# A change to a kernel

A Trainium2 kernel in raw Bass. Each change is traced through the code before it is run; then its result is given, and at the end why.

## The inputs

From the reference program:

~~~python
kernel_name = 'mk_xattn_ffn_d1_seqx_r8_ae4e09'
~~~

The reference program's inputs, by name, type and shape:

~~~text
x: float32 [8, 128, 128]
ctx_1024: float32 [8, 128, 128]
L0_xattn_wq: float32 [128, 128]
L0_xattn_bq: float32 [128]
L0_xattn_wk: float32 [128, 128]
L0_xattn_bk: float32 [128]
L0_xattn_wv: float32 [128, 128]
L0_xattn_bv: float32 [128]
L0_xattn_wo: float32 [128, 128]
L0_xattn_bo: float32 [128]
L0_ffn_norm_scale: float32 [128]
L0_ffn_gate_w: float32 [32, 128]
L0_ffn_gate_b: float32 [32]
L0_ffn_w1: float32 [32, 256, 128]
L0_ffn_b1: float32 [32, 256]
L0_ffn_w2: float32 [32, 128, 128]
L0_ffn_b2: float32 [32, 128]
~~~

## The kernel

This version passes the check below. Parts that the changes do not touch are left out, as marked.

~~~python
from contextlib import ExitStack
import numpy as np
import concourse.bass as bass
from concourse import mybir
F32 = mybir.dt.float32
BF16 = mybir.dt.bfloat16
I32 = mybir.dt.int32
U32 = mybir.dt.uint32
ALU = mybir.AluOpType
ACT = mybir.ActivationFunctionType
AX = mybir.AxisListType
P = 128
B = 8
D = 128
H = 16
DK = D // H
G = 4
HP = H // 2
E = 32
K = 4
FF = 128
TOK = B * P
C = 64
UNITS = 64
TILES = 48
# ... lines 26 to 34 left out
PARTS = ((0, 1), (1, 4), (4, 8))
ROW = D + 4
# ... lines 37 to 42 left out
C_NEXT, C_HALF, C_PART, C_MASK = C_PAIR + 1, C_PAIR + 2, C_PAIR + 3, C_PAIR + 4
C_BQ, C_BK, C_BV, C_END = C_MASK + 4, C_MASK + 8, C_MASK + 9, C_MASK + 11
C_BQF = C_MASK + 10
GH = H // G
SLOTS = 3
# ... lines 48 to 51 left out
def shape_constants(bq, bk, bv):
# ... lines 53 to 66 left out
    c[:, C_MASK:C_MASK + GH] = p[:, None] // DK % GH == np.arange(GH)[None, :]
    c[p, C_BQ + p // DK % GH] = bq
    c[:, C_BK] = bk
    c[:, C_BV] = bv
    c[:, C_BQF] = bq
    return c
def blank_rows():
    r = np.zeros((C, E, ROW), np.float32)
    r[:, :, D] = K * TOK + C * np.arange(E)[None, :] + np.arange(C)[:, None]
    return r
def build(nc, x, ctxT, wqkvT, woT, bo, scale, gateT, gate_b, w12T, b12, blank, consts, out):
    ctx = ExitStack()
    def sb(name, shape, dt=F32):
        return ctx.enter_context(nc.sbuf_tensor(name, shape, dt))
    def sem(name):
        return ctx.enter_context(nc.semaphore(name))
    with ctx:
        routed = nc.dram_tensor("routed", (E * TOK, ROW), F32, kind="Internal").ap()
        returned = nc.dram_tensor("returned", (K * TOK + C * E + TILES * P, D), F32, kind="Internal").ap()
        x_sb = sb("x_sb", [P, B, D])
        xbo = sb("xbo", [P, B, D])
        cT_all = sb("cT_all", [P, B, P])
        yT_all = sb("yT_all", [P, B, P])
        wqkv_sb = sb("wqkv_sb", [P, 3 * D])
        wo_sb = sb("wo_sb", [P, D])
        bo_sb = sb("bo_sb", [P, D])
        sc_sb = sb("sc_sb", [P, D])
        gate_sb = sb("gate_sb", [P, E])
        gb_sb = sb("gb_sb", [P, E])
        g_sb = sb("g_sb", [P, E])
        cst = sb("cst", [P, C_END])
# ... lines 98 to 105 stand in the diff
        tri_bf = sb("tri_bf", [P, P], BF16)
        sel = sb("sel", [P, GH, P], BF16)
        id_bf = sb("id_bf", [P, P], BF16)
        less_base = sb("less_base", [P, E], BF16)
        bo_full = sb("bo_full", [P, D])
        ones_bf = sb("ones_bf", [P, P], BF16)
        ones_f = sb("ones_f", [P, P])
        ident = cst[:, C_ID:C_ID + P]
# ... lines 114 to 122 left out
        v_ext = sb("v_ext", [P, 2, H, 32])
# ... lines 124 to 130 left out
        rden = sb("rden", [P, H, 1])
# ... lines 132 to 146 left out
        rows = sb("rows", [P, SLOTS, K, ROW])
# ... lines 148 to 179 left out
        aside = sb("aside", [P, TILES])
        xt = sb("xt", [P, TILES, ROW])
        xtT = sb("xtT", [P, 2, 2, P])
        glu = sb("glu", [P, 2, 2, FF])
        lin = sb("lin", [P, 2, 2, FF])
        sg = sb("sg", [P, 2, 2, FF])
        gs = sb("gs", [P, 2, 2, FF])
        hid = sb("hid", [P, 2, 2, FF])
        hidT = sb("hidT", [P, 2, 2, P])
        dest_all = sb("dest_all", [P, TILES], U32)
        fin = w12_sb[:, :, :].rearrange("p e c -> p (e c)")[:, 0:B * K * D].rearrange("p (b k d) -> p b k d", b=B, k=K)
        acc = y_all
        y_slots = [pT[:, i // 2, 1, 2 * (i % 2):2 * (i % 2) + 2, :] for i in range(U)]
        scores = [ctx.enter_context(nc.psum_tensor(f"scores{i}", [P, 1024], F32)) for i in range(2)]
# ... lines 194 to 206 stand in the diff
        qa_mm = sem("qa_mm")
        qb_mm = sem("qb_mm")
        kT_mm = sem("kT_mm")
        v_mm = sem("v_mm")
        qa_done = sem("qa_done")
        qb_done = sem("qb_done")
        kT_done = sem("kT_done")
        max_done = [sem("max_done0"), sem("max_done1")]
        split_done = [sem("split_done0"), sem("split_done1")]
        bo_mm = sem("bo_mm")
        bo_done = sem("bo_done")
# ... lines 218 to 221 left out
        ln_ld = sem("ln_ld")
        wo_ld = sem("wo_ld")
        ffw_ld = sem("ffw_ld")
        bias_ld = sem("bias_ld")
        filled = sem("filled")
        const_set = sem("const_set")
        pool_set = sem("pool_set")
        st1_done = sem("st1_done")
        mv1_done = sem("mv1_done")
        pool_turn = sem("pool_turn")
        dve_turn = sem("dve_turn")
# ... lines 233 to 240 stand in the diff
        yT_done = sem("yT_done")
        v_done = sem("v_done")
        x_ld = [sem(f"x_ld{i}") for i in range(3)]
        c_ld = [sem(f"c_ld{i}") for i in range(3)]
        s_mm = [sem("s_mm0"), sem("s_mm1")]
# ... lines 246 to 255 left out
        x2_done = sem("x2_done")
# ... lines 257 to 327 left out
        def load_kept(engine, b):
            src = returned[0:K * TOK, :].rearrange("(b p k) d -> b p k d", k=K, p=P)
            engine.dma_start(fin[:, b, :, :], src[b]).then_inc(fin_ld[b], 16)
# ... lines 331 to 333 left out
        def weighted_sum(engine, bs):
            engine.wait_ge(w_done, 1)
            engine.wait_ge(xr_done, B)
            for k in range(K):
                for b in bs:
# ... lines 339 to 341 left out
                        engine.wait_ge(fin_ld[b], 16)
                    engine.scalar_tensor_tensor(out=acc[:, b, :], in0=fin[:, b, k, :], scalar=w_all[:, b, k:k + 1],
                                                in1=acc[:, b, :] if k else xr[:, b, :],
                                                op0=ALU.mult, op1=ALU.add).then_inc(acc_done[b], 1)
        @block.sync
# ... lines 347 to 355 stand in the diff
            sp.dma_start(gate_sb[:, :], gateT).then_inc(wo_ld, 16)
            sp.dma_start(b_sb[:, :], b12).then_inc(bias_ld, 16)
            sp.dma_start(routed.rearrange("(e r) c -> r e c", e=E)[0:C], blank).then_inc(filled, 16)
            sp.wait_ge(c_ld[2], 16)
            sp.wait_ge(wo_ld, 32)
            for j in range(B):
                e0, e1 = j * E // B, (j + 1) * E // B
                sp.dma_start(w12_sb[:, e0:e1, :], w12T[:, e0:e1, :]).then_inc(ffw_ld, 16)
            sp.wait_ge(tab_done, 1)
            row_a = table(sp, mybir.EngineType.SP, 1, 0, 4, E * TOK - C)
            for i in range(SLOTS):
                sp.wait_ge(sent[i], 16 * K * len(range(i, B, SLOTS)))
            for q in range(PAIRS):
                d = q - SINGLES
                if d >= 0:
                    if d == 0:
                        sp.wait_ge(tab_done, 3)
                    row_d = table(sp, mybir.EngineType.SP, 1, FIRST + 4 * d, 4, E * TOK - C)
                    row_q = row_d[0:2]
                else:
                    if q % 2 == 0 and q:
                        row_a = table(sp, mybir.EngineType.SP, 1, 2 * q, 4, E * TOK - C)
                    row_q = row_a[2 * (q % 2):2 * (q % 2) + 2]
                if q >= U:
                    sp.wait_ge(xa_ld[q % U], fetched(q - U))
                for h in range(2):
                    landed = first_ld if q == 0 and h == 0 else xa_ld[q % U]
                    sp.dma_start(xt[0:C, 2 * q + h, :], routed[bass.ds(row_q[h], C), :]).then_inc(landed, 16)
                if q % 2 == 1 and q < SINGLES - 1:
                    load_starts(sp, (q + 1) // 2)
                if d >= 0:
                    if d >= 2:
                        sp.wait_ge(xb_ld[d % 2], 32 * (d // 2))
                    for h in range(2):
                        sp.dma_start(xt[C:P, 2 * q + h, :], routed[bass.ds(row_d[2 + h], C), :]).then_inc(xb_ld[d % 2], 16)
            for i in range(len(ITEMS) - U, len(ITEMS)):
                sp.wait_ge(back[i % U], sent_back(i))
            for b in (0, 2, 4, 6):
                load_kept(sp, b)
            for b in (0, 2, 4, 6):
                store_out(sp, b)
            sp.wait_ge(out_st, 16 * B)
        @block.gpsimd
        def _(pool):
# ... lines 400 to 438 stand in the diff
                pool.wait_ge(filled, 16)
                pool.sem_inc(pool_turn, 1)
                for k in ks:
                    pool.indirect_dma_start(
                        out=routed, out_offset=bass.IndirectOffsetOnAxis(ap=pos[:, r % SLOTS, k:k + 1], axis=0),
                        in_=rows[:, r % SLOTS, k, :], in_offset=None).then_inc(sent[r % SLOTS], 16)
            def root(c):
# ... lines 446 to 449 left out
                pool.tensor_scalar(ve2[:, :], mv2[:, 1:2], 1.0 + EPS, EPS * EPS, ALU.mult, ALU.add).then_inc(ve2_done, 1)
                pool.wait_ge(ve2_done, c + 1)
                pool.tensor_tensor(rs2[:, :], ve2[:, :], half_neg[:, 0:1], ALU.pow).then_inc(rs2_done, 1)
            def write_codes(r):
# ... lines 454 to 456 left out
                pool.tensor_copy(rows[:, r % SLOTS, :, D], cst[:, C_CODE + K * r:C_CODE + K * (r + 1)]).then_inc(code_set, 1)
            def add_counts(r):
                pool.wait_ge(rank_mm, r + 1)
                pool.tensor_tensor(m_sum[:, :], m_sum[:, :], m_bf[:, :], ALU.add).then_inc(msum_done, 1)
                pool.wait_ge(code_set, r + 1)
            for s in range(B):
# ... lines 463 to 468 stand in the diff
                    scatter(e, range(K))
            write_codes(B - 3)
            write_codes(B - 2)
            add_counts(B - 3)
# ... lines 473 to 483 left out
            for i, tiles in enumerate(ITEMS):
# ... lines 485 to 487 left out
                for h, t in enumerate(tiles):
                    pool.indirect_dma_start(
                        out=returned, out_offset=bass.IndirectOffsetOnAxis(ap=dest_all[:, t:t + 1], axis=0),
                        in_=y_slots[i % U][:, h, :], in_offset=None).then_inc(back[i % U], 16)
        @block.scalar
# ... lines 493 to 498 stand in the diff
            def copy(dst, src):
                return act.activation(dst, src, ACT.Copy)
            def by_row(src):
                return src.rearrange("p (b s) -> p b s", s=P)
            def take_y(i, src):
                lo, hi = PARTS[i]
                act.wait_ge(yT_mm, i + 1)
                copy(yT_all[:, lo:hi, :], by_row(src)).then_inc(yT_done, 1)
            def take_q(src):
                act.wait_ge(qa_mm, 1)
                for j in range(GH // 2):
                    act.activation(qm[:, 4:8, j, :], by_row(src), ACT.Identity, bias=cst[:, C_BQ + j:C_BQ + j + 1],
                                   scale=cst[:, C_MASK + j:C_MASK + j + 1]).then_inc(qa_done, 1)
            def take_k(i, src):
                lo, hi = PARTS[i]
                act.wait_ge(kT_mm, i + 1)
# ... lines 515 to 522 stand in the diff
                               ACT.Exp, scale=float(DK) ** -0.5).then_inc(exp_done[half], 1)
            take_y(0, bank[0][:, 0:P])
            act.wait_ge(cst_ld, 16)
            take_k(0, bank[4][:, 0:P])
            def take_x2(c):
                act.wait_ge(tmp_done, c + 1)
                copy(x2[:, c, :], wo_ps).then_inc(x2_done, 1)
            def write_rows(c):
                if c >= SLOTS:
                    act.wait_ge(sent[c % SLOTS], 16 * K * (c // SLOTS))
                act.wait_ge(rs2_done, c + 1)
                act.activation(rows[:, c % SLOTS, :, 0:D], tmp[:, None, :].to_broadcast([P, K, D]), ACT.Copy,
                               scale=rs2[:, 0:1]).then_inc(rows_done, 1)
            def take_on(c):
                act.wait_ge(onT_mm, c + 1)
                copy(onT[:, :], onT_ps).then_inc(onT_done, 1)
            def take_o(b):
                act.wait_ge(pv_mm, b + 1)
                copy(oT[:, :, :], bank[7]).then_inc(oT_done, 1)
            def take_t(c, src):
                act.wait_ge(tT_mm, c + 1)
                copy(tT[:, :], src).then_inc(tT_done, 1)
            for s in range(B):
# ... lines 546 to 550 left out
                if b >= 0:
                    exp_half(1, b)
                act.wait_ge(mT_mm[0], a + 1)
                copy(mT_sb[0:64, :], mT_ps[0][0:64, :]).then_inc(mT_done[0], 1)
                if s == 0:
# ... lines 556 to 579 stand in the diff
            take_t(B - 2, tT_late)
            take_x2(B - 2)
            write_rows(B - 2)
            take_on(B - 1)
            take_t(B - 1, tT_late)
            take_x2(B - 1)
            write_rows(B - 1)
# ... lines 587 to 592 left out
            def take_rows(i):
                act.wait_ge(xtT_mm, i + 1)
                n = len(ITEMS[i])
                copy(xtT[:, i % 2, 0:n, :], bank[4 + i % 2][:, 0:n * P].rearrange("p (h s) -> p h s", h=n)).then_inc(xtT_done, 1)
            def pstep(i):
# ... lines 598 to 600 left out
                if i >= 1:
                    for h in range(len(ITEMS[i - 1])):
                        act.wait_ge(hidT_mm, BEFORE[i - 1] + h + 1)
                        copy(hidT[:, 1 - par, h, :], bank[6 + h][:, 0:P]).then_inc(hidT_done, 1)
# ... lines 605 to 610 left out
                if i >= 1:
# ... lines 612 to 615 left out
                    copy(y_slots[(i - 1) % U][:, 0:n, :],
# ... lines 617 to 641 left out
            for i, b in enumerate(PE_ROWS):
                act.wait_ge(weighed_mm, i + 1)
                copy(acc[:, b, :], bank[i][:, 0:D]).then_inc(acc_done[b], K)
                store_out(act, b)
        @block.tensor
        def _(pe):
            def busy(k, b=7):
# ... lines 649 to 655 stand in the diff
                for b in range(lo, hi):
                    ins = pe.transpose(dst[:, (b - lo) * P:(b - lo + 1) * P], y_all[:, b, :], ident)
                ins.then_inc(yT_mm, 1)
            def project_k(i, dst):
                lo, hi = PARTS[i]
                pe.wait_ge(c_ld[i], 16)
                pe.matmul(dst, wqkv_sb[:, D:2 * D], cT_all[:, lo:hi, :], start=True, stop=True).then_inc(kT_mm, 1)
            def project_q(i, dst):
                lo, hi = PARTS[i]
# ... lines 665 to 671 stand in the diff
                return pe.matmul(bank[g][:, j * P:(j + 1) * P], qm[group(g), r, j, :], kT_sb[group(g), r, :],
                                 start=True, stop=True)
            def shift(g, j):
                pe.matmul(bank[g][:, j * P:(j + 1) * P], sel[group(g), j, :], mT_sb[group(g), :], start=True, stop=False)
            def shifted(g, r, j):
                return pe.matmul(bank[g][:, j * P:(j + 1) * P], kT_sb[group(g), r, :], qm[group(g), r, j, :],
                                 start=False, stop=True)
            def scores_block(half, row_plain, row_shifted):
                mine, other = (2 * half, 2 * half + 1), (2 - 2 * half, 3 - 2 * half)
                last = None
                for i in range(2 * GH):
                    if row_plain is not None and i < GH:
                        for g in mine:
                            last = plain(g, row_plain, i)
                        if i == GH - 1:
                            last.then_inc(s_mm[half], 1)
# ... lines 688 to 695 left out
            def weigh_values(half, par):
                for g in range(2):
                    for j in range(GH):
                        ins = pe.matmul(bank[7][32 * j:32 * j + 32, (2 * half + g) * P:(2 * half + g + 1) * P],
                                        v_ext[:, par, GH * (2 * half + g) + j, :], pT[:, half, g, j, :], start=True, stop=True)
                return ins
            def turn_max(half, r):
                pe.wait_ge(split_done[half], r + 1)
                pe.matmul(mT_ps[half][64 * half:64 * half + 64, :], mx[:, 2 * half:2 * half + 2, :], id_bf[:, :],
                          start=True, stop=True).then_inc(mT_mm[half], 1)
            def turn_on(c):
# ... lines 707 to 712 stand in the diff
            def rank(e):
                pe.wait_ge(m_done, e + 1)
                pe.wait_ge(msum_done, e + 2)
                pe.matmul(rank_ps, tri_bf[:, :], m_bf[:, :], start=True, stop=False)
                pe.matmul(rank_ps, ones_bf[:, :], m_sum[:, :], start=False, stop=True).then_inc(rank_mm, 1)
# ... lines 718 to 722 left out
            def turn_t(c, dst):
                pe.wait_ge(tmp_done, c + 1)
                pe.transpose(dst, tmp[:, :], ident).then_inc(tT_mm, 1)
# ... lines 726 to 729 left out
            project_k(0, bank[4][:, 0:P])
            pe.wait_ge(cst_ld, 16)
            turn_y(0, bank[0])
            busy(1)
            project_q(0, bank[2][:, 0:P]).then_inc(qb_mm, 1)
            busy(2)
            for s in range(B):
                a, b, c, e = s, s - 1, s - 2, s - 3
                if s == 0:
                    pe.wait_ge(kT_done, 1)
                    pe.wait_ge(qb_done, 1)
                if s == 1:
# ... lines 742 to 748 stand in the diff
                    pe.wait_ge(exp_done[0], b + 1)
                    pe.wait_ge(mT_done[1], b + 1)
                scores_block(0, a, b if b >= 0 else None)
                if s == 0:
                    scores_block(1, 0, None)
# ... lines 754 to 765 stand in the diff
                    if b >= 1:
                        pe.wait_ge(oT_done, b)
                    pe.wait_ge(v_done, b + 2 if b + 2 < B else B)
                    weigh_values(0, b % 2)
                if c >= 0:
                    if c >= 1:
                        pe.wait_ge(g_done, c)
                        project_o(c)
                if s >= 1:
                    turn_max(0, a)
# ... lines 776 to 814 stand in the diff
            pe.wait_ge(mT_done[1], B)
            turn_on(B - 2)
            scores_block(0, None, B - 1)
            pe.wait_ge(onT_done, B - 1)
            rank(B - 3)
            pe.wait_ge(g_done, B - 2)
            project_o(B - 2)
# ... lines 822 to 825 left out
            turn_t(B - 2, tT_late)
            busy(1, 3)
            turn_o(B - 1)
            gate(B - 2, g_late)
            busy(2, 3)
            pe.wait_ge(plhot_done, B - 2)
            turn_on(B - 1)
            pe.wait_ge(x2_done, B - 1)
            busy(2, 3)
            project_o(B - 1)
            rank(B - 2)
            busy(4, 3)
            turn_t(B - 1, tT_late)
            busy(2, 3)
            pe.wait_ge(g_done, B - 1)
            gate(B - 1, g_late)
            busy(5, 3)
# ... lines 843 to 848 left out
            busy(9)
# ... lines 850 to 852 left out
            def turn_rows(i):
# ... lines 854 to 862 left out
                for h, t in enumerate(ITEMS[i]):
                    ins = pe.transpose(bank[4 + i % 2][:, h * P:(h + 1) * P], xt[:, t, 0:D], ident)
                ins.then_inc(xtT_mm, 1)
            def bias(dst, t, cols):
# ... lines 867 to 869 left out
                pe.matmul(dst[0:C, :], oh_unit[:, t:t + 1].to_broadcast([P, C]), bias_tab[:, cols], start=True, stop=False)
                pe.matmul(dst[C:P, :], hot_b.to_broadcast([P, C]), bias_tab[:, cols], start=True, stop=False)
            def product(dst, t, src, cols):
                q, h = t // 2, t % 2
                w_b = wb[:, q - SINGLES, h, cols] if q >= SINGLES else w12_sb[:, t, cols]
                pe.matmul(dst[0:C, :], src[:, 0:C], w12_sb[:, bass.ds(first_of[t], 1), cols], start=False, stop=True)
                return pe.matmul(dst[C:P, :], src[:, C:P], w_b, start=False, stop=True)
            def pstep(i):
                par = i % 2
                if i < len(ITEMS):
# ... lines 880 to 886 left out
                    for h, t in enumerate(tiles):
                        dst = bank[par][:, h * 2 * FF:(h + 1) * 2 * FF]
                        bias(dst, t, slice(0, 2 * FF))
                        ins = product(dst, t, xtT[:, par, h, :], slice(0, 2 * FF))
# ... lines 891 to 908 left out
                if i >= 1:
                    if i >= 3:
                        pe.wait_ge(ysb_done, i - 2)
                    for h, t in enumerate(ITEMS[i - 1]):
                        dst = bank[3 - par][:, h * D:(h + 1) * D]
                        bias(dst, t, slice(2 * FF, 2 * FF + D))
                        pe.wait_ge(hidT_done, BEFORE[i - 1] + h + 1)
# ... lines 916 to 922 stand in the diff
            first_of = table(pe, mybir.EngineType.PE, 0, 0, 4, E - 1)
            busy(10)
            turn_rows(0)
            for i in range(len(ITEMS) + 1):
                pstep(i)
            busy(20)
# ... lines 929 to 932 left out
            for i, b in enumerate(PE_ROWS):
                pe.matmul(bank[i][:, 0:D], ident, xr[:, b, :], start=True, stop=False)
            busy(24)
            for i, b in enumerate(PE_ROWS):
# ... lines 937 to 941 left out
        def _(dve):
            dve.memset(ones_bf[:, :], 1.0).then_inc(const_set, 1)
            dve.memset(ones_f[:, :], 1.0).then_inc(const_set, 1)
            def stats(lo, hi):
                for b in range(lo, hi):
                    dve.bn_stats(st1[:, b, :], x_sb[:, b, :]).then_inc(st1_done, 1)
            def variance(lo, hi):
                for b in range(lo, hi):
                    dve.wait_ge(st1_done, b + 1)
                    dve.bn_aggr(mv1[:, b, :], st1[:, b, :]).then_inc(mv1_done, 1)
                dve.wait_ge(mv1_done, hi)
                dve.tensor_scalar(ve1[:, lo:hi], mv1[:, lo:hi, 1], EPS, None, ALU.add).then_inc(ve1_done, 1)
            def normalise(i):
                dve.wait_ge(rs1_done, i + 1)
                for b in range(*PARTS[i]):
                    dve.tensor_scalar(y_all[:, b, :], x_sb[:, b, :], mv1[:, b, 0:1], rs1[:, b:b + 1],
                                      ALU.subtract, ALU.mult).then_inc(y_done, 1)
            def take_q(r, src, js):
                shape = [P, js.stop - js.start, P]
                dve.scalar_tensor_tensor(out=qm[:, r, js, :], in0=src[:, None, :].to_broadcast(shape),
                                         scalar=cst[:, C_BQF:C_BQF + 1],
                                         in1=cst[:, C_MASK + js.start:C_MASK + js.stop, None].to_broadcast(shape),
                                         op0=ALU.add, op1=ALU.mult).then_inc(qb_done, 1)
# ... lines 965 to 973 stand in the diff
            take_q(0, bank[2][:, 0:P], slice(0, GH))
            normalise(1)
            dve.tensor_copy(id_bf[:, :], ident).then_inc(const_set, 1)
            dve.tensor_scalar(sel[:, :, :], cst[:, C_IOTA:C_IOTA + GH, None].to_broadcast([P, GH, P]),
                              cst[:, C_PAIR:C_PAIR + 1], -1.0, ALU.is_equal, ALU.mult).then_inc(const_set, 1)
            def row_max(half, r):
                mine = slice(2 * half, 2 * half + 2)
                dve.wait_ge(s_mm[half], r + 1)
# ... lines 982 to 986 left out
                dve.tensor_tensor(mx_parts[:, mine, 0:GH, 0], mx_words[:, mine, 0:GH], mx_parts[:, mine, 0:GH, 1],
                                  ALU.subtract).then_inc(split_done[half], 1)
            def row_counts(e):
                dve.wait_ge(hot_done, e + 1)
                dve.wait_ge(msum_done, e + 2)
                with nc.allow_low_precision(reason="sums of at most four zeros and ones are exact"):
                    dve.tensor_reduce(m_bf[:, :], hot[:, :, :].rearrange("p k e -> p e k"), AX.X,
                                      ALU.add).then_inc(m_done, 1)
            def row_stats(c):
                dve.wait_ge(wo_mm, c + 1)
                dve.bn_stats(st2[:, :], wo_ps).then_inc(st2_done, 1)
                dve.wait_ge(st2_done, c + 1)
                if c >= 1:
                    dve.wait_ge(ve2_done, c)
                dve.bn_aggr(mv2[:, :], st2[:, :]).then_inc(mv2_done, 1)
            def row_scaled(c):
                dve.wait_ge(mv2_done, c + 1)
                if c >= 1:
                    dve.wait_ge(tT_mm, c)
                    dve.wait_ge(rows_done, c)
                dve.scalar_tensor_tensor(out=tmp[:, :], in0=wo_ps, scalar=mv2[:, 0:1],
                                         in1=sc_sb[:, :], op0=ALU.subtract, op1=ALU.mult).then_inc(tmp_done, 1)
            def row_places(e):
                dve.wait_ge(rank_mm, e + 1)
                dve.tensor_tensor(pl_hot[:, :, :], hot[:, :, :], rank_ps[:, None, :].to_broadcast([P, K, E]),
# ... lines 1012 to 1015 left out
                with nc.allow_low_precision(reason="row numbers below 2**15 are exact"):
                    dve.tensor_reduce(pos[:, e % SLOTS, :], pl_hot[:, :, :], AX.X, ALU.add).then_inc(pos_done, 1)
            def row_values(b):
                o16 = bank[4].rearrange("p (h d) -> p h d", h=H)
                dve.wait_ge(o_mm, b + 1)
                dve.reciprocal(rden[:, :, :], o16[:, :, DK:DK + 1]).then_inc(rden_done, 1)
# ... lines 1022 to 1024 left out
                dve.tensor_tensor(on[:, :].rearrange("p (h d) -> p h d", h=H), o16[:, :, 0:DK],
                                  rden[:, :, :].to_broadcast([P, H, DK]), ALU.mult).then_inc(on_done, 1)
            def row_choice(c, src):
                dve.wait_ge(gate_mm, c + 1)
                dve.wait_ge(rs2_done, c + 1)
                dve.scalar_tensor_tensor(out=g_sb[:, :], in0=src, scalar=rs2[:, 0:1], in1=gb_sb[:, :],
                                         op0=ALU.mult, op1=ALU.add).then_inc(g_done, 1)
# ... lines 1032 to 1036 left out
                dve.wait_ge(topi_done, c + 1)
                dve.tensor_tensor(hot[:, :, :], cst[:, None, C_IOTA:C_IOTA + E].to_broadcast([P, K, E]),
                                  topi[:, 0:K, None].to_broadcast([P, K, E]), ALU.is_equal).then_inc(hot_done, 1)
            dve.wait_ge(pool_set, 4)
            for s in range(B):
# ... lines 1042 to 1047 stand in the diff
                    for r in range(4, 8):
# ... lines 1049 to 1060 stand in the diff
                        take_q(r, bank[5][:, (r - 1) * P:r * P], slice(0, GH))
                    dve.wait_ge(x_ld[2], 16)
# ... lines 1063 to 1071 stand in the diff
                if c >= 0:
                    row_choice(c, g_ps)
            row_counts(B - 3)
            row_places(B - 3)
            row_stats(B - 2)
            row_scaled(B - 2)
# ... lines 1078 to 1080 left out
            row_stats(B - 1)
            row_places(B - 2)
            row_scaled(B - 1)
# ... lines 1084 to 1086 left out
            dve.tensor_tensor(ew[:, :, :], top[:, :, 0:K], top[:, :, 0:1].to_broadcast([P, B, K]),
                              ALU.subtract).then_inc(wsub_done, 1)
            dve.wait_ge(cnt_mm, 1)
            dve.tensor_scalar(share[:, :], bank[7][0:UNITS, 0:E], 1.0 / C, 0.5 / C - 0.5 - 1.0 / C, ALU.mult,
                              ALU.add).then_inc(plan_step, 1)
            dve.tensor_copy(cnt[:, :], bank[7][0:UNITS, 0:E]).then_inc(plan_step, 1)
            dve.wait_ge(plan_step, 2)
            dve.tensor_scalar(whole[:, :], share[:, :], ROUND, None, ALU.add).then_inc(plan_step, 1)
            dve.wait_ge(plan_step, 3)
            dve.tensor_scalar(nt[:, :], whole[:, :], -ROUND, 0.0, ALU.add, ALU.max).then_inc(plan_step, 1)
            dve.wait_ge(plan_step, 4)
            dve.tensor_tensor_scan(incl[:, :], ones_e[:, :], nt[:, :], 0.0, ALU.mult, ALU.add).then_inc(plan_step, 1)
            dve.wait_ge(plan_step, 5)
            dve.tensor_tensor(excl[:, :], incl[:, :], nt[:, :], ALU.subtract).then_inc(plan_step, 1)
            dve.tensor_scalar(past[:, :], incl[:, :], cst[0:UNITS, C_P:C_P + 1], None, ALU.is_le).then_inc(plan_step, 1)
            dve.wait_ge(plan_step, 7)
            dve.tensor_reduce(ecol[:, :], past[:, :], AX.X, ALU.add).then_inc(plan_step, 1)
# ... lines 1104 to 1106 left out
            dve.tensor_scalar(e_hot[:, :], cst[0:UNITS, C_IOTA:C_IOTA + E], plan[:, 0:1], None,
                              ALU.is_equal).then_inc(plan_step, 1)
            dve.wait_ge(plan_step, 10)
            dve.tensor_tensor_reduce(out=junk[:, 0, :], in0=e_hot[:, :], in1=excl[:, :], scale=1.0, scalar=0.0,
                                     op0=ALU.mult, op1=ALU.add, accum_out=base_i[:, :]).then_inc(plan_step, 1)
            dve.tensor_tensor_reduce(out=junk[:, 1, :], in0=e_hot[:, :], in1=cnt[:, :], scale=1.0, scalar=0.0,
                                     op0=ALU.mult, op1=ALU.add, accum_out=cnt_i[:, :]).then_inc(plan_step, 1)
            dve.wait_ge(plan_step, 12)
            dve.tensor_scalar(a_i[:, :], base_i[:, :], cst[0:UNITS, C_NEXT:C_NEXT + 1], -float(C), ALU.subtract,
                              ALU.mult).then_inc(plan_step, 1)
            dve.tensor_scalar(m_i[:, :], cnt_i[:, :], -float(C), 0.0, ALU.add, ALU.max).then_inc(plan_step, 1)
# ... lines 1118 to 1120 left out
            dve.scalar_tensor_tensor(out=plan[:, 1:2], in0=plan[:, 0:1], scalar=float(TOK), in1=r0_i[:, :],
                                     op0=ALU.mult, op1=ALU.add).then_inc(plan_step, 1)
            dve.tensor_tensor(plan[:, 2:3], a_i[:, :], r0_i[:, :], ALU.subtract).then_inc(plan_step, 1)
            dve.tensor_tensor(plan[:, 3:4], cnt_i[:, :], r0_i[:, :], ALU.subtract).then_inc(plan_step, 1)
            dve.wait_ge(plan_step, 18)
            dve.tensor_tensor(diag[:, :, :], cst[0:UNITS, None, C_ID:C_ID + UNITS].to_broadcast([UNITS, 4, UNITS]),
                              plan[:, :, None].to_broadcast([UNITS, 4, UNITS]), ALU.mult).then_inc(diag_done, 1)
# ... lines 1128 to 1131 left out
            dve.tensor_scalar(oh_unit[:, :], bank[6][:, 0:UNITS], cst[:, C_PART:C_PART + 1], None,
# ... lines 1133 to 1138 left out
            for part, units in ((slice(0, C), slice(0, TILES)), (slice(C, P), slice(TILES, UNITS))):
                low, high = (bank[6][part, a * UNITS:(a + 1) * UNITS][:, units] for a in (2, 3))
                n = units.stop - units.start
                dve.tensor_scalar(inv[part, 0, 0:n], low, cst[part, C_HALF:C_HALF + 1], None, ALU.is_gt).then_inc(inv_done, 1)
                dve.tensor_scalar(inv[part, 1, 0:n], high, cst[part, C_HALF:C_HALF + 1], None,
                                  ALU.is_le).then_inc(inv_done, 1)
            dve.wait_ge(inv_done, 5)
            dve.tensor_tensor(inv[0:C, 2, :], inv[0:C, 0, :], inv[0:C, 1, :], ALU.max).then_inc(inv_done, 1)
            dve.tensor_tensor(inv[C:P, 2, 0:DOUBLE], inv[C:P, 0, 0:DOUBLE], inv[C:P, 1, 0:DOUBLE],
                              ALU.max).then_inc(inv_done, 1)
            dve.wait_ge(inv_done, 7)
            dve.wait_ge(btab_set, 6)
            dve.tensor_tensor(aside[0:C, :], inv[0:C, 2, :], cst[0:C, C_DUMMY:C_DUMMY + TILES], ALU.mult).then_inc(aside_done, 1)
            dve.tensor_tensor(aside[C:P, FIRST:TILES], inv[C:P, 2, 0:DOUBLE], cst[C:P, C_DUMMY + FIRST:C_DUMMY + TILES],
                              ALU.mult).then_inc(aside_done, 1)
            dve.wait_ge(aside_done, 2)
            dve.wait_ge(x2_done, B)
            for b in range(B):
                dve.bn_stats(st3[:, b, :], x2[:, b, :]).then_inc(st3_done, 1)
            for b in range(B):
# ... lines 1159 to 1161 left out
            dve.tensor_scalar(ve3[:, :], mv3[:, :, 1], EPS, None, ALU.add).then_inc(ve3_done, 1)
            dve.wait_ge(ew_done, 1)
            dve.tensor_reduce(sw[:, :], ew[:, :, :], AX.X, ALU.add).then_inc(sw_done, 1)
# ... lines 1165 to 1167 left out
            dve.tensor_tensor(w_all[:, :, :], ew[:, :, :], rsw[:, :, None].to_broadcast([P, B, K]),
                              ALU.mult).then_inc(w_done, 1)
            def pstep(i):
# ... lines 1171 to 1174 left out
                dve.tensor_tensor(dest_all[:, t:t + n], xt[:, t:t + n, D], aside[:, t:t + n], ALU.max).then_inc(code_done, 1)
                dve.wait_ge(h_mm, i + 1)
                dve.tensor_scalar(glu[mine], hb[:, :, 0:FF], LIMIT, None, ALU.min).then_inc(glu_done, 1)
                dve.tensor_scalar(lin[mine], hb[:, :, FF:2 * FF], LIMIT, -LIMIT, ALU.min, ALU.max).then_inc(lin_done, 1)
# ... lines 1179 to 1183 left out
                dve.scalar_tensor_tensor(out=hid[mine], in0=lin[mine], scalar=1.0, in1=gs[mine],
                                         op0=ALU.add, op1=ALU.mult).then_inc(hid_done, 1)
            def residual(b):
                if b == 0:
                    dve.wait_ge(rs3_done, 1)
                    dve.tensor_scalar(a3[:, :], rs3[:, :], 1.0, None, ALU.add).then_inc(a3_done, 1)
                    dve.tensor_tensor(c3[:, :], mv3[:, :, 0], rs3[:, :], ALU.mult).then_inc(a3_done, 1)
                    dve.wait_ge(a3_done, 2)
                dve.tensor_scalar(xr[:, b, :], x2[:, b, :], a3[:, b:b + 1], c3[:, b:b + 1],
                                  ALU.mult, ALU.subtract).then_inc(xr_done, 1)
# ... lines 1194 to 1200 left out
def kernel(x, ctx_1024, L0_xattn_wq, L0_xattn_bq, L0_xattn_wk, L0_xattn_bk, L0_xattn_wv, L0_xattn_bv,
# ... lines 1202 to 1205 left out
    w1 = np.asarray(L0_ffn_w1).reshape(E, FF, 2, D)
    b1 = np.asarray(L0_ffn_b1).reshape(E, FF, 2).transpose(0, 2, 1).reshape(E, 2 * FF)
    b2 = np.asarray(L0_ffn_b2)
    arrays = {
        "x": np.asarray(x).reshape(B, P, D).transpose(1, 0, 2),
        "ctxT": np.asarray(ctx_1024).reshape(TOK, D).T,
# ... lines 1212 to 1215 left out
        "w12T": np.concatenate([w1.transpose(3, 0, 2, 1).reshape(D, E, 2 * FF),
# ... lines 1217 to 1229 left out
~~~

## The check

Each version is built for the chip and then run in the instruction-level simulator with its race detector on. The run must end, and the outputs must be finite and agree with the reference within bounds. A version can fail by a data race, a semaphore race, a deadlock, NaN or inf, wrong values, a read of memory that it has not written, or a refusal by the build. The simulator fills memory that was never written with NaN and refuses most reads of bytes that still belong to an earlier tile. The race detector takes semaphore waits and drains, with what follows from them, as order. Queue order serves between TensorE's matmuls and transposes, except in the row-tile case below; on another engine it does not order a compute instruction's write after an earlier compute instruction's read, whatever the distance. It also counts as data races, when nothing orders them, two engines on one PSUM bank and 32-partition quadrant, reads included; two matmuls from different row tiles of one tiling mode into one bank and quadrant; and two Pool instructions in which different Q7 cores both read or both write the same 16 partitions, the cores being counted from each operand's start partition. A wait on an engine's compute instruction covers its earlier compute instructions. Most reads of SBUF or PSUM bytes last written under another tensor's name are refused, padding included.

## Change 1, to the kernel above

~~~diff
--- before.py
+++ after.py
@@ -98,8 +98,7 @@
         w12_sb = sb("w12_sb", [P, E, 2 * FF + D])
         wb = sb("wb", [P, WB, 2, 2 * FF + D])
         b_sb = sb("b_sb", [3 * E, 2 * FF + D])
-        b_res = sb("b_res", [3 * E, 2, 2 * FF + D])
-        b_part = sb("b_part", [3 * E, 3, 2 * FF + D], BF16)
+        b_res = sb("b_res", [2 * E, 2, 2 * FF + D])
         bias_tab = sb("bias_tab", [P, 2 * FF + D], BF16)
         oh_first = sb("oh_first", [P, E], BF16)
         oh_unit = sb("oh_unit", [P, UNITS], BF16)
@@ -194,13 +193,13 @@
         bank = [scores[0][:, 0:512], scores[0][:, 512:1024], scores[1][:, 0:512], scores[1][:, 512:1024]]
         bank += [ctx.enter_context(nc.psum_tensor(f"bank{i}", [P, 512], F32))[:, :] for i in range(4, 8)]
         mT_ps = [bank[4][:, 0:P], bank[6][:, 0:P]]
-        v_ps = bank[7][:, 0:D]
+        v_ps = bank[7][:, 0:2 * D].rearrange("p (r d) -> p r d", r=2)
         onT_ps = bank[6][:, P:2 * P]
         wo_ps = bank[5][:, P:P + D]
         tT_ps = bank[5][:, 2 * P:3 * P]
         g_ps = bank[5][:, 3 * P:3 * P + E]
         rank_ps = bank[6][:, 2 * P:2 * P + E]
-        bo_ps = bank[4][:, P:2 * P]
+        bo_ps = bank[5][:, 0:P]
         tT_late = bank[1][:, 0:P]
         g_late = bank[0][:, 0:E]
         cst_ld = sem("cst_ld")
@@ -233,8 +232,9 @@
         ve1_done = sem("ve1_done")
         rs1_done = sem("rs1_done")
         xbo_done = sem("xbo_done")
-        bsplit = sem("bsplit")
+        bres_done = sem("bres_done")
         btab_set = sem("btab_set")
+        btab_part = sem("btab_part")
         wb_ld = [sem(f"wb_ld{i}") for i in range(WB // 2)]
         y_done = sem("y_done")
         yT_mm = sem("yT_mm")
@@ -347,9 +347,8 @@
         def _(sp):
             ctx_rows = ctxT.rearrange("i (b t) -> i b t", b=B)
             sp.dma_start(x_sb[:, 0:1, :], x[:, 0:1, :]).then_inc(x_ld[0], 16)
+            sp.dma_start(cT_all[:, 0:1, :], ctx_rows[:, 0:1]).then_inc(c_ld[0], 16)
             sp.dma_start(x_sb[:, 1:4, :], x[:, 1:4, :]).then_inc(x_ld[1], 16)
-            sp.dma_start(cT_all[:, 0:1, :], ctx_rows[:, 0:1]).then_inc(c_ld[0], 16)
-            sp.dma_start(cT_all[:, 1:4, :], ctx_rows[:, 1:4]).then_inc(c_ld[1], 16)
             sp.dma_start(x_sb[:, 4:8, :], x[:, 4:8, :]).then_inc(x_ld[2], 16)
             sp.dma_start(cT_all[:, 4:8, :], ctx_rows[:, 4:8]).then_inc(c_ld[2], 16)
             sp.dma_start(wo_sb[:, :], woT).then_inc(wo_ld, 16)
@@ -400,39 +399,41 @@
             pool.memset(half_neg[:, :], -0.5).then_inc(pool_set, 1)
             pool.memset(v_ext[:, :, :, :], 0.0).then_inc(pool_set, 1)
             pool.memset(mx[:, :, :], 0.0).then_inc(pool_set, 1)
-            pool.memset(rows[:, :, :, :], 0.0).then_inc(pool_set, 1)
+            pool.memset(rows[:, :, :, D:ROW], 0.0).then_inc(pool_set, 1)
+            pool.memset(bias_tab[:, :], 0.0).then_inc(btab_set, 1)
+            pool.memset(aside[:, :], 0.0).then_inc(btab_set, 1)
             pool.wait_ge(pool_set, 4)
             pool.memset(v_ext[:, :, :, DK:DK + 1], 1.0).then_inc(pool_set, 1)
-            for i, (lo, hi) in enumerate(PARTS):
+            def root_one(i):
+                lo, hi = PARTS[i]
                 pool.wait_ge(ve1_done, i + 1)
                 pool.tensor_tensor(rs1[:, lo:hi], ve1[:, lo:hi], half_neg[:, 0:hi - lo], ALU.pow).then_inc(rs1_done, 1)
-            for i in range(3):
-                pool.wait_ge(x_ld[i], 16)
+            def add_bo(lo, hi):
+                pool.wait_ge(bo_done, 1)
+                for b in range(lo, hi):
+                    pool.tensor_tensor(xbo[:, b, :], x_sb[:, b, :], bo_full[:, :], ALU.add).then_inc(xbo_done, 1)
+            root_one(0)
+            root_one(1)
             pool.wait_ge(cst_ld, 16)
             pool.tensor_scalar(m_sum[:, :], cst[:, C_BASE:C_BASE + E], 1.0 / P, None, ALU.mult).then_inc(msum_done, 1)
             pool.tensor_scalar(less_base[:, :], cst[:, C_BASE:C_BASE + E], -1.0 / P, None, ALU.mult).then_inc(msum_done, 1)
-            pool.wait_ge(bo_done, 1)
-            pool.tensor_tensor(xbo[:, :, :], x_sb[:, :, :], bo_full[:, None, :].to_broadcast([P, B, D]),
-                               ALU.add).then_inc(xbo_done, 1)
-            pool.memset(bias_tab[:, :], 0.0).then_inc(btab_set, 1)
-            pool.memset(aside[:, :], 0.0).then_inc(btab_set, 1)
             pool.tensor_scalar(oh_first[:, :], cst[:, C_IOTA:C_IOTA + E], cst[:, C_PART:C_PART + 1], None,
                                ALU.is_equal).then_inc(btab_set, 1)
-            pool.wait_ge(bias_ld, 16)
-            pool.tensor_copy(b_part[:, 0, :], b_sb[:, :]).then_inc(bsplit, 1)
-            pool.wait_ge(bsplit, 1)
-            pool.tensor_tensor(b_res[:, 0, :], b_sb[:, :], b_part[:, 0, :], ALU.subtract).then_inc(bsplit, 1)
-            pool.wait_ge(bsplit, 2)
-            pool.tensor_copy(b_part[:, 1, :], b_res[:, 0, :]).then_inc(bsplit, 1)
-            pool.wait_ge(bsplit, 3)
-            pool.tensor_tensor(b_res[:, 1, :], b_res[:, 0, :], b_part[:, 1, :], ALU.subtract).then_inc(bsplit, 1)
-            pool.wait_ge(bsplit, 4)
-            pool.tensor_copy(b_part[:, 2, :], b_res[:, 1, :]).then_inc(bsplit, 1)
-            pool.wait_ge(bsplit, 5)
-            pool.wait_ge(btab_set, 3)
-            for j in range(3):
-                pool.tensor_copy(bias_tab[E * j:E * (j + 1), :], b_part[E * j:E * (j + 1), j, :]).then_inc(btab_set, 1)
-                pool.wait_ge(btab_set, 4 + j)
+            for i in range(3):
+                pool.wait_ge(x_ld[i], 16)
+            root_one(2)
+            pool.wait_ge(s_mm[0], 2)
+            pool.wait_ge(btab_part, 1)
+            pool.tensor_tensor(b_res[:, 0, :], b_sb[0:2 * E, :], bias_tab[0:2 * E, :], ALU.subtract).then_inc(bres_done, 1)
+            pool.wait_ge(s_mm[0], 3)
+            add_bo(0, B // 2)
+            pool.wait_ge(s_mm[1], 3)
+            add_bo(B // 2, B)
+            def split_again():
+                pool.wait_ge(s_mm[0], 4)
+                pool.wait_ge(btab_part, 2)
+                pool.wait_ge(bres_done, 1)
+                pool.tensor_tensor(b_res[0:E, 1, :], b_res[0:E, 0, :], bias_tab[0:E, :], ALU.subtract).then_inc(bres_done, 1)
             def scatter(r, ks):
                 pool.wait_ge(rows_done, r + 1)
                 pool.wait_ge(pos_done, r + 1)
@@ -463,6 +464,8 @@
                 c, e = s - 2, s - 3
                 if c >= 0:
                     root(c)
+                if s == 2:
+                    split_again()
                 if e >= 0:
                     write_codes(e)
                     add_counts(e)
@@ -493,6 +496,8 @@
         def _(act):
             act.dma_start(wqkv_sb[:, :], wqkvT).then_inc(wqkv_ld, 16)
             act.dma_start(cst[:, :], consts).then_inc(cst_ld, 16)
+            ctx_rows = ctxT.rearrange("i (b t) -> i b t", b=B)
+            act.dma_start(cT_all[:, 1:4, :], ctx_rows[:, 1:4]).then_inc(c_ld[1], 16)
             act.dma_start(bo_sb[:, :], bo.to_broadcast([P, D])).then_inc(ln_ld, 16)
             act.dma_start(sc_sb[:, :], scale.to_broadcast([P, D])).then_inc(ln_ld, 16)
             act.dma_start(gb_sb[:, :], gate_b.to_broadcast([P, E])).then_inc(ln_ld, 16)
@@ -515,8 +520,17 @@
                 act.activation(kT_sb[:, lo:hi, :], by_row(src), ACT.Identity,
                                bias=cst[:, C_BK:C_BK + 1]).then_inc(kT_done, 1)
             def take_v(r):
-                act.wait_ge(v_mm, r + 1)
-                copy(v_ext[:, r % 2, :, 0:DK], v_ps.rearrange("p (h d) -> p h d", h=H)).then_inc(v_done, 1)
+                act.wait_ge(v_mm, max(r + 1, 2))
+                copy(v_ext[:, r % 2, :, 0:DK], v_ps[:, r % 2, :].rearrange("p (h d) -> p h d", h=H)).then_inc(v_done, 1)
+            def round_bias(i):
+                n = (3 - i) * E
+                if i == 0:
+                    act.wait_ge(bias_ld, 16)
+                    act.wait_ge(btab_set, 1)
+                else:
+                    act.wait_ge(bres_done, i)
+                src = b_res[0:n, i - 1, :] if i else b_sb[:, :]
+                copy(bias_tab[0:n, :], src).then_inc(btab_part, 1)
             def exp_half(half, r):
                 act.wait_ge(st_mm[half], r + 1)
                 act.activation(pT[:, half, :, :, :], scores[half][:, :].rearrange("p (j i s) -> p j i s", j=2, i=HP // 2),
@@ -556,24 +570,32 @@
                     take_k(1, bank[6][:, P:4 * P])
                     act.wait_ge(pool_set, 5)
                     take_v(0)
+                    take_v(1)
                 if b >= 0:
                     take_o(b)
-                if c >= 0:
+                if c >= 1:
                     take_x2(c)
                     write_rows(c)
                 exp_half(0, a)
-                if s == 0:
-                    take_k(2, bank[7])
                 if s == 1:
                     take_y(2, bank[5])
-                if c >= 0:
+                if c >= 1:
                     take_t(c, tT_ps)
                 act.wait_ge(mT_mm[1], a + 1)
                 copy(mT_sb[64:128, :], mT_ps[1][64:128, :]).then_inc(mT_done[1], 1)
-                if a < B - 1:
+                if s == 0:
+                    take_k(2, bank[7])
+                    round_bias(0)
+                if 1 <= a < B - 1:
                     take_v(a + 1)
                 if s == 1:
                     take_q(bank[5])
+                if c == 0:
+                    take_x2(c)
+                    take_t(c, tT_ps)
+                    write_rows(c)
+                if s in (2, 4):
+                    round_bias(s // 2)
             take_on(B - 2)
             exp_half(1, B - 1)
             take_o(B - 1)
@@ -649,7 +671,7 @@
                 for _ in range(k):
                     pe.matmul(bank[b], ones_bf[:, :], ones_bf[:, None, :].to_broadcast([P, 4, P]), start=True, stop=True)
             pe.wait_ge(const_set, 1)
-            busy(10)
+            busy(9)
             def turn_y(i, dst):
                 lo, hi = PARTS[i]
                 pe.wait_ge(y_done, hi)
@@ -665,7 +687,7 @@
                 pe.wait_ge(yT_done, i + 1)
                 return pe.matmul(dst, wqkv_sb[:, 0:D], yT_all[:, lo:hi, :], start=True, stop=True)
             def project_v(r):
-                pe.matmul(v_ps, cT_all[:, r, :], wqkv_sb[:, 2 * D:3 * D], start=True, stop=True).then_inc(v_mm, 1)
+                pe.matmul(v_ps[:, r % 2, :], cT_all[:, r, :], wqkv_sb[:, 2 * D:3 * D], start=True, stop=True).then_inc(v_mm, 1)
             def group(g):
                 return slice(32 * g, 32 * g + 32)
             def plain(g, r, j):
@@ -707,6 +729,7 @@
                 pe.wait_ge(on_done, c + 1)
                 pe.transpose(onT_ps, on[:, :], ident).then_inc(onT_mm, 1)
             def project_o(c):
+                pe.wait_ge(xbo_done, c + 1)
                 pe.matmul(wo_ps, ident, xbo[:, c, :], start=True, stop=False)
                 pe.wait_ge(onT_done, c + 1)
                 pe.matmul(wo_ps, onT[:, :], wo_sb[:, :], start=False, stop=True).then_inc(wo_mm, 1)
@@ -742,7 +765,6 @@
                     pe.wait_ge(kT_done, 2)
                     pe.wait_ge(qb_done, 4)
                 if s == 4:
-                    pe.wait_ge(kT_done, 3)
                     pe.wait_ge(qa_done, 2)
                     pe.wait_ge(qb_done, 8)
                 if b >= 0:
@@ -754,12 +776,16 @@
                     turn_y(1, bank[5])
                     project_k(1, bank[6][:, P:4 * P])
                     project_v(0)
+                    project_v(1)
                     pe.wait_ge(const_set, 4)
                     turn_max(0, 0)
                     project_q(1, bank[5][:, 0:3 * P]).then_inc(qb_mm, 1)
                 if s == 1:
                     pe.wait_ge(const_set, 5)
-                    pe.wait_ge(bo_done, 1)
+                    pe.wait_ge(wo_ld, 32)
+                    pe.matmul(bo_ps, cst[:, C_BV:C_BV + 1].to_broadcast([P, P]), wo_sb[:, :],
+                              start=True, stop=True).then_inc(bo_mm, 1)
+                    pe.wait_ge(kT_done, 3)
                 if c >= 0:
                     turn_on(c)
                 if b >= 0:
@@ -776,39 +802,37 @@
                 if b >= 0:
                     pe.wait_ge(exp_done[1], b + 1)
                     weigh_values(1, b % 2).then_inc(pv_mm, 1)
-                if c == 0:
-                    pe.wait_ge(xbo_done, 1)
-                    pe.wait_ge(qa_done, 2)
-                    pe.wait_ge(qb_done, 8)
-                    project_o(0)
                 if e >= 0:
                     rank(e)
                 pe.wait_ge(mT_done[0], a + 1)
                 scores_block(1, a if s else None, a)
                 if s == 0:
-                    pe.wait_ge(wo_ld, 32)
-                    pe.matmul(bo_ps, cst[:, C_BV:C_BV + 1].to_broadcast([P, P]), wo_sb[:, :],
-                              start=True, stop=True).then_inc(bo_mm, 1)
-                    pe.wait_ge(v_done, 1)
-                    project_k(2, bank[7])
                     pe.wait_ge(kT_done, 2)
                     turn_max(1, 0)
-                    pe.wait_ge(kT_done, 3)
-                    project_v(1)
+                    pe.wait_ge(v_done, 2)
+                    project_k(2, bank[7])
                 else:
                     if s == 1:
+                        pe.wait_ge(bo_done, 1)
                         turn_y(2, bank[5])
+                    if c == 0:
+                        pe.wait_ge(qa_done, 2)
+                        pe.wait_ge(qb_done, 8)
+                        project_o(0)
                     turn_o(b)
                     if a < B - 1:
                         project_v(a + 1)
-                    if s == 1:
-                        project_q(2, bank[5]).then_inc(qa_mm, 1)
-                    if c >= 0:
+                    if c >= 1:
                         pe.wait_ge(x2_done, c + 1)
                         turn_t(c, tT_ps)
                     if e >= 0:
                         pe.wait_ge(plhot_done, e + 1)
                     turn_max(1, a)
+                    if s == 1:
+                        project_q(2, bank[5]).then_inc(qa_mm, 1)
+                    if c == 0:
+                        pe.wait_ge(x2_done, 1)
+                        turn_t(c, tT_ps)
                     if c >= 0:
                         gate(c, g_ps)
             pe.wait_ge(exp_done[0], B)
@@ -916,7 +940,8 @@
                         ins = product(dst, t, hidT[:, 1 - par, h, :], slice(2 * FF, 2 * FF + D))
                     ins.then_inc(y_mm, 1)
             pe.wait_ge(ffw_ld, 16 * B)
-            pe.wait_ge(btab_set, 6)
+            pe.wait_ge(btab_set, 3)
+            pe.wait_ge(btab_part, 3)
             busy(14)
             pe.wait_ge(tab_done, 1)
             pe.wait_ge(inv_done, 1)
@@ -965,9 +990,9 @@
             dve.wait_ge(x_ld[0], 16)
             stats(0, 1)
             variance(0, 1)
+            normalise(0)
             dve.wait_ge(x_ld[1], 16)
             stats(1, 4)
-            normalise(0)
             variance(1, 4)
             dve.wait_ge(cst_ld, 16)
             dve.wait_ge(qb_mm, 1)
@@ -1042,6 +1067,9 @@
                 a, b, c, e = s, s - 1, s - 2, s - 3
                 row_max(0, a)
                 if s == 1:
+                    dve.wait_ge(bo_mm, 1)
+                    dve.wait_ge(ln_ld, 48)
+                    dve.tensor_tensor(bo_full[:, :], bo_ps, bo_sb[:, :], ALU.add).then_inc(bo_done, 1)
                     normalise(2)
                 if s == 2:
                     dve.wait_ge(qa_done, 2)
@@ -1049,12 +1077,15 @@
                         take_q(r, bank[5][:, (r - 4) * P:(r - 3) * P], slice(GH // 2, GH))
                 if e >= 0:
                     row_counts(e)
-                if c >= 0:
+                if c >= 1:
                     row_stats(c)
                     row_scaled(c)
                 if e >= 0:
                     row_places(e)
                 row_max(1, a)
+                if c == 0:
+                    row_stats(c)
+                    row_scaled(c)
                 if s == 0:
                     dve.wait_ge(qb_mm, 2)
                     for r in range(1, 4):
@@ -1063,9 +1094,6 @@
                     stats(4, 8)
                     variance(4, 8)
                     dve.tensor_copy(tri_bf[:, :], cst[:, C_TRI:C_TRI + P]).then_inc(const_set, 1)
-                    dve.wait_ge(bo_mm, 1)
-                    dve.wait_ge(ln_ld, 48)
-                    dve.tensor_tensor(bo_full[:, :], bo_ps, bo_sb[:, :], ALU.add).then_inc(bo_done, 1)
                     dve.memset(ones_e[:, :], 1.0).then_inc(const_set, 1)
                 if b >= 0:
                     row_values(b)
~~~

### Trace

1. Hunks in order.
 - Buffers: `b_part` goes; `b_res` shrinks to `[2 * E, 2, ...]`.
 - PSUM: `v_ps` becomes two halves of bank 7's first 256 columns; `bo_ps` moves from bank 4 to bank 5, columns 0:128.
 - Semaphores: `bsplit` becomes `bres_done`; `btab_part` is new.
 - SP and ACT queues: the `c_ld[1]` load moves to ACT, and `c_ld[0]` goes ahead of `x_ld[1]`.
 - Pool: smaller `rows` memset, early `bias_tab` and `aside` memsets, `root_one`, `add_bo` per row block, the residual steps, `split_again` at s == 2.
 - ACT: `take_v` waits for at least 2, `round_bias`, reordered `take_k(2)`, `take_x2`, `take_t`, `write_rows`.
 - PE: `busy(9)`, two `project_v` at s = 0, `project_o` waits `xbo_done` c + 1, `bo_ps` matmul at s = 1, reordered `project_k(2)`, `project_o(0)`, `project_q(2)`; final wait `btab_set` 3 plus `btab_part` 3.
 - DVE: `normalise(0)` earlier, `bo_full` at s = 1, `row_stats(0)` and `row_scaled(0)` after `row_max(1, a)`.

2. Bias split. `round_bias(0)` writes `bias_tab[0:96]` from `b_sb` after `bias_ld` 16 and `btab_set` 1, the latter raised by `pool.memset(bias_tab[:, :], 0.0)`. Pool waits `btab_part` 1 and forms `b_res[:, 0, :]` over rows 0:64. `round_bias(1)` waits `bres_done` 1 and rewrites rows 0:64. `split_again` waits `btab_part` 2 and `bres_done` 1 and forms rows 0:32 of `b_res[.., 1, :]`; `round_bias(2)` waits `bres_done` 2. Rows 64:96, 32:64 and 0:32 end with the first, second and third part. Every exchange between ACT and Pool is closed by a semaphore, and all operands start at partition 0, so the same Q7 core serves each partition.

3. Can the Pool waits on `s_mm` hold PE in a circle? `s_mm[0]` rises once per `scores_block(0, a, ..)` with a plain row: 1 at s = 0, 2 at s = 1, 3 at s = 2, 4 at s = 3. `add_bo(0, 4)` waits 3 and gives `xbo_done` 1 to 4; PE needs `xbo_done` 1 in `project_o(0)`, which comes after `scores_block(0, ...)` and `scores_block(1, ...)` of s = 2. `add_bo(4, 8)` waits `s_mm[1]` 3, also issued before `project_o(0)`. `split_again` follows `root(0)` and waits `s_mm[0]` 4, at the head of PE's s = 3. PE's s = 2 tail needs `x2_done` 1 and `tT_done` 1 from ACT, which `take_x2(0)` and `take_t(0)` give ahead of `write_rows(0)` and its wait for `rs2_done` 1. No cycle there.

4. `v_ps`, bank 7. At s = 0 `project_v(0)` and `project_v(1)` write the two halves, and `take_v` waits `max(r + 1, 2)`, so ACT reads only after both. `project_k(2, bank[7])` follows `pe.wait_ge(v_done, 2)`. At s = 1 `weigh_values(0, 0)` into bank 7 follows the new `pe.wait_ge(kT_done, 3)`. From s = 1 on, `project_v(a + 1)` follows `turn_o(b)`, whose body is left out; its position there is unchanged. At s = 2 the wait on `v_done` b + 2 = 3 keeps `weigh_values` off ACT's read. The removed `kT_done` 3 at s == 4 is covered by the one at s = 1.

5. `bo_ps`, bank 5. At s = 1 PE has passed `qb_done` 4, so DVE's reads of `project_q(1)` in bank 5 are over. DVE waits `bo_mm` 1 and `ln_ld` 48 (three loads of 16) and writes `bo_full`; `turn_y(2, bank[5])` waits `bo_done` 1. `project_q(2, bank[5])` calls for `yT_done` 3, so ACT's `take_y(2)` is over. `project_o(0)` waits `qa_done` 2 and `qb_done` 8, so both readers of `bank[5]` have left it. DVE reads `wo_ps` first and ACT reads it after `tmp_done`; `turn_t(0)` then waits `x2_done` 1. The bank is handed over each time by a wait.

6. The s = 2 order across engines. PE: `project_o(0)`, `turn_o(1)`, `project_v(3)`, `turn_max(1, 2)`, `turn_t(0)`, `gate(0)`. DVE: `row_max(1, 2)`, `row_stats(0)`, `row_scaled(0)`, `row_values(1)`, `row_choice(0)`. ACT: `take_v(3)`, `take_x2(0)`, `take_t(0)`, `write_rows(0)`, `round_bias(1)`. Each need is met by an item earlier in its producer's list, so this runs on.

7. `rows` memset now covers only `D:ROW`. Columns 0:D are written by `write_rows(c)` before `rows_done`, and column D by `write_codes`; `scatter` waits `rows_done`. No unwritten byte is read.

8. Waits belonging to the removed Pool block. Before, `btab_set` rose 3 times (two memsets, `oh_first`) and 3 times more in the loop `pool.tensor_copy(bias_tab[E * j:E * (j + 1), :], ...)`, reaching 6. After, the loop is gone and `round_bias` raises `btab_part` instead. The total on `btab_set` is 3: `bias_tab`, `aside`, `oh_first`. PE's wait was lowered: `pe.wait_ge(btab_set, 3)`. Who else waits on it? DVE, between the `inv` steps and `aside`: `dve.wait_ge(inv_done, 7)` then `dve.wait_ge(btab_set, 6)`. No hunk touches that line; the last DVE hunk is far above, at `row_values(b)`.

9. Could an unseen line bring `btab_set` to 6? In the passing code Pool waits `btab_set` 3, then 4, 5, 6 straight after its own increments, which accounts for exactly six printed increments, and both consumers asked for 6. The lines left out are unchanged by the diff, and no printed one adds three more. So the value stops at 3 and DVE stands at `dve.wait_ge(btab_set, 6)`.

10. What follows. `aside` is never multiplied out, `aside_done` stays 0, and DVE never reaches the statistics of `x2` or its own `pstep`. PE's `pstep` and ACT need DVE's clamped values, `glu` and `hid`, so they stall. SP stalls on `back`, which needs `dest_all` from DVE. The program cannot end. The page on debugging hangs in the Trainium skill names an unsatisfiable semaphore wait as a usual cause of a hang at kernel level.

11. Weighing. The split, the bank moves and the reorderings close on printed waits. The stale count of 6 on `btab_set` fails on every schedule, and no earlier fault was found. Forecast: the run hangs with DVE waiting on `btab_set`.

Verdict before the run: it deadlocks (chance of passing: 3 in 100).

### Result

The version deadlocked.

~~~text
DeadlockException: Deadlock detected!
simulate(): machine quiescent with 24 timeline(s) still parked — deadlock:
  core 0 I-1288: parked on SemWait { wait: SyncWait { sync_type: semaphore, id: 217, ant_name: Some("glu_done"), wait_mode: sem_ge_imm, wait_value: Some(1), wait_reg: None }, receive_overhead_ns: 8 }
  core 0 I-2625: parked on SemWait { wait: SyncWait { sync_type: semaphore, id: 215, ant_name: Some("xtT_done"), wait_mode: sem_ge_imm, wait_value: Some(2), wait_reg: None }, receive_overhead_ns: 29 }
[cut]
~~~

## Trying a fix

Step 8 found this fault. The parked waits for `glu_done` 1 and `xtT_done` 2 fit DVE standing at `btab_set` 6, with 3 reached; the message is cut before naming that wait. DVE needs only the three remaining Pool increments, which include the `aside` memset.

~~~diff
--- before.py
+++ after.py
@@ -1176,5 +1176,5 @@
                               ALU.max).then_inc(inv_done, 1)
             dve.wait_ge(inv_done, 7)
-            dve.wait_ge(btab_set, 6)
+            dve.wait_ge(btab_set, 3)
             dve.tensor_tensor(aside[0:C, :], inv[0:C, 2, :], cst[0:C, C_DUMMY:C_DUMMY + TILES], ALU.mult).then_inc(aside_done, 1)
             dve.tensor_tensor(aside[C:P, FIRST:TILES], inv[C:P, 2, 0:DOUBLE], cst[C:P, C_DUMMY + FIRST:C_DUMMY + TILES],
~~~

Count 3 covers the `bias_tab` memset, the `aside` memset and `oh_first`, so DVE may write `aside` and go on. PE keeps its own waits for `btab_set` 3 and `btab_part` 3 before it reads `bias_tab`. The wait adds no edge of a circle. The remaining risk is a wrong value in the reordered early steps, or a fault behind the stuck wait, that the deadlock hid; the printed handovers make that the smaller weight. Chance of passing: 88 in 100.

The patched version passed the check.

The run confirms that the stale count was the fault and that no second failure lay behind it in the simulator; the patched version was not run on a chip. The patch cures the fault: DVE still waits for every increment that `btab_set` gets, `aside`'s memset among them. It gives up nothing of the change. A wait for 2 would also cover both memsets, but no run tested it.

## Why change 1 failed

The rule that decides the case is that a wait for more than the sum of all increments of its semaphore never ends. It comes from the code's arithmetic; the debugging page of the Trainium skill lists unsatisfiable semaphore waits as a cause of hangs, so a chip would hang too (not run). Before the change, the three increments of the Pool loop that copied `b_part` into `bias_tab` made the total equal to DVE's wait.

The trace in hindsight. Steps 8 and 9 decided it, and both hold. Step 4 rested on the left-out body of `turn_o`, and step 9 on the left-out lines holding no increment of `btab_set`. The patched version passes with that single line altered, so the check found no fault in what steps 2 to 7 examined: the bias split, the shared use of banks 5 and 7, the `s_mm` waits and the smaller `rows` memset. No run tested those hunks one by one.

To carry over. When a change removes a block that increments a semaphore or moves its increments to a new one, recount the total and compare it with every remaining wait on that semaphore on every engine, including lines the diff does not touch.
